# Activation-engine schedule: the pixel regrouping calls and the helper that copies the projected keys

A Trainium2 kernel in raw Bass, reviewed for correctness before it was run.

## The reference

~~~python
import numpy as np
import jax
import jax.numpy as jnp
def _softmax(x, axis=-1):
    return jax.nn.softmax(x, axis=axis)
def _gelu(x):
    return jax.nn.gelu(x, approximate=True)
def _silu(x):
    return jax.nn.silu(x)
def _sigmoid(x):
    return jax.nn.sigmoid(x)
def _layernorm(x, axis=-1, eps=1e-05):
    m = jnp.mean(x, axis=axis, keepdims=True)
    v = jnp.var(x, axis=axis, keepdims=True)
    return (x - m) / jnp.sqrt(v + eps)
def _scatter_add(tgt, idx, src, axis=0):
    return tgt.at[idx].add(src)
def _segment_sum(src, seg, n):
    return jax.ops.segment_sum(src, seg, n)
kernel_name = 'mk_vit_tower_d1_tok_img256_r4_731083'
def setup_inputs(seed: int=0):
    np.random.seed(seed)
    _w = jnp.asarray
    def _rec_inputs():
        import jax
        import jax.numpy as jnp
        _rk = jax.random.key(seed)
        x = -0.0003702 + 0.999946 * jax.random.normal(jax.random.fold_in(_rk, 1), (64, 1, 224, 224), jnp.float32)
        return x
    x = _rec_inputs()
    def _L0_tok_setup():
        import jax, jax.numpy as jnp
        import numpy as np
        PH, PW = (64, 25)
        SH, SW = (64, 12)
        def _unfold(x, ph, pw, sh, sw):
            B, C, H, W = x.shape
            nh = (H - ph) // sh + 1
            nw = (W - pw) // sw + 1
            rows = jnp.arange(nh)[:, None] * sh + jnp.arange(ph)[None, :]
            cols = jnp.arange(nw)[:, None] * sw + jnp.arange(pw)[None, :]
            p = x[:, :, rows, :]
            p = p[:, :, :, :, cols]
            p = jnp.transpose(p, (0, 2, 4, 1, 3, 5))
            return p.reshape(B, nh * nw, C * ph * pw)
        key = jax.random.key(seed)
        kx, kw = jax.random.split(key, 2)
        x = jax.random.normal(kx, (64, 1, 64, 1000), dtype=jnp.float32)
        in_dim = 1 * PH * PW
        weight = jax.random.normal(kw, (in_dim, 64), dtype=jnp.float32) / np.sqrt(in_dim).astype(np.float32)
        bias = jnp.zeros((64,), dtype=jnp.float32)
        return {'x': x, 'weight': weight, 'bias': bias}
    _L0_tok_all = _L0_tok_setup()
    _L0_tok_in = {k: v for k, v in _L0_tok_all.items() if k in ('weight', 'bias')}
    del _L0_tok_all
    def _L0_attn_setup():
        import jax, jax.numpy as jnp
        import numpy as np
        B, N, C, H = (4, 256, 64, 8)
        HD = C // H
        BN_EPS = 1e-05
        key = jax.random.key(seed)
        ks = jax.random.split(key, 6)
        def w(k, shape, sc=0.02):
            return jax.random.normal(k, shape, jnp.float32) * sc
        return {'x': jax.random.normal(ks[0], (B, N, C), jnp.float32), 'w_qkv': w(ks[1], (3 * C, C)), 'b_qkv': jnp.zeros((3 * C,), jnp.float32), 'w_proj': w(ks[2], (C, C)), 'b_proj': jnp.zeros((C,), jnp.float32), 'scale': jnp.float32(HD ** (-0.5)), 'riem_scale': jnp.float32(HD ** (-0.5)), 'grassman_scale': jnp.float32(HD ** (-0.5)), 'bn_gamma': jnp.ones((3 * H,), jnp.float32), 'bn_beta': jnp.zeros((3 * H,), jnp.float32), 'bn_mean': jnp.zeros((3 * H,), jnp.float32), 'bn_var': jnp.ones((3 * H,), jnp.float32), 'conv_w': w(ks[3], (H, 3 * H)), 'conv_b': jnp.zeros((H,), jnp.float32)}
    _L0_attn_all = _L0_attn_setup()
    _L0_attn_in = {k: v for k, v in _L0_attn_all.items() if k in ('w_qkv', 'b_qkv', 'w_proj', 'b_proj', 'scale', 'riem_scale', 'grassman_scale', 'bn_gamma', 'bn_beta', 'bn_mean', 'bn_var', 'conv_w', 'conv_b')}
    del _L0_attn_all
    def _L0_ffn_setup():
        import jax, jax.numpy as jnp
        import numpy as np
        E, D, H, TOP_K = (6, 64, 64, 2)
        ROUTER_H = D // 2
        key = jax.random.key(seed)
        ks = jax.random.split(key, 12)
        s = 1.0 / np.sqrt(D)
        sh = 1.0 / np.sqrt(H)
        sr = 1.0 / np.sqrt(ROUTER_H)
        return {'features': jax.random.normal(ks[0], (8, 1024, D), dtype=jnp.float32), 'router_w1': jax.random.uniform(ks[1], (D, ROUTER_H), jnp.float32, -s, s), 'router_b1': jnp.zeros((ROUTER_H,), jnp.float32), 'router_w2': jax.random.uniform(ks[2], (ROUTER_H, E), jnp.float32, -sr, sr), 'router_b2': jnp.zeros((E,), jnp.float32), 'expert_w1': jax.random.uniform(ks[3], (E, D, H), jnp.float32, -s, s), 'expert_b1': jnp.zeros((E, H), jnp.float32), 'expert_w2': jax.random.uniform(ks[4], (E, H, H), jnp.float32, -sh, sh), 'expert_b2': jnp.zeros((E, H), jnp.float32), 'expert_w3': jax.random.uniform(ks[5], (E, H, D), jnp.float32, -sh, sh), 'expert_b3': jnp.zeros((E, D), jnp.float32)}
    _L0_ffn_all = _L0_ffn_setup()
    _L0_ffn_in = {k: v for k, v in _L0_ffn_all.items() if k in ('router_w1', 'router_b1', 'router_w2', 'router_b2', 'expert_w1', 'expert_b1', 'expert_w2', 'expert_b2', 'expert_w3', 'expert_b3')}
    del _L0_ffn_all
    return {'x': x, 'L0_tok_weight': _L0_tok_in['weight'], 'L0_tok_bias': _L0_tok_in['bias'], 'L0_attn_w_qkv': _L0_attn_in['w_qkv'], 'L0_attn_b_qkv': _L0_attn_in['b_qkv'], 'L0_attn_w_proj': _L0_attn_in['w_proj'], 'L0_attn_b_proj': _L0_attn_in['b_proj'], 'L0_attn_scale': _L0_attn_in['scale'], 'L0_attn_riem_scale': _L0_attn_in['riem_scale'], 'L0_attn_grassman_scale': _L0_attn_in['grassman_scale'], 'L0_attn_bn_gamma': _L0_attn_in['bn_gamma'], 'L0_attn_bn_beta': _L0_attn_in['bn_beta'], 'L0_attn_bn_mean': _L0_attn_in['bn_mean'], 'L0_attn_bn_var': _L0_attn_in['bn_var'], 'L0_attn_conv_w': _L0_attn_in['conv_w'], 'L0_attn_conv_b': _L0_attn_in['conv_b'], 'L0_ffn_router_w1': _L0_ffn_in['router_w1'], 'L0_ffn_router_b1': _L0_ffn_in['router_b1'], 'L0_ffn_router_w2': _L0_ffn_in['router_w2'], 'L0_ffn_router_b2': _L0_ffn_in['router_b2'], 'L0_ffn_expert_w1': _L0_ffn_in['expert_w1'], 'L0_ffn_expert_b1': _L0_ffn_in['expert_b1'], 'L0_ffn_expert_w2': _L0_ffn_in['expert_w2'], 'L0_ffn_expert_b2': _L0_ffn_in['expert_b2'], 'L0_ffn_expert_w3': _L0_ffn_in['expert_w3'], 'L0_ffn_expert_b3': _L0_ffn_in['expert_b3']}
def reference(x, L0_tok_weight, L0_tok_bias, L0_attn_w_qkv, L0_attn_b_qkv, L0_attn_w_proj, L0_attn_b_proj, L0_attn_scale, L0_attn_riem_scale, L0_attn_grassman_scale, L0_attn_bn_gamma, L0_attn_bn_beta, L0_attn_bn_mean, L0_attn_bn_var, L0_attn_conv_w, L0_attn_conv_b, L0_ffn_router_w1, L0_ffn_router_b1, L0_ffn_router_w2, L0_ffn_router_b2, L0_ffn_expert_w1, L0_ffn_expert_b1, L0_ffn_expert_w2, L0_ffn_expert_b2, L0_ffn_expert_w3, L0_ffn_expert_b3):
    import jax
    import jax.numpy as jnp
    def _L0_tok_ref(x, weight, bias):
        import jax, jax.numpy as jnp
        import numpy as np
        PH, PW = (64, 25)
        SH, SW = (64, 12)
        def _unfold(x, ph, pw, sh, sw):
            B, C, H, W = x.shape
            nh = (H - ph) // sh + 1
            nw = (W - pw) // sw + 1
            rows = jnp.arange(nh)[:, None] * sh + jnp.arange(ph)[None, :]
            cols = jnp.arange(nw)[:, None] * sw + jnp.arange(pw)[None, :]
            p = x[:, :, rows, :]
            p = p[:, :, :, :, cols]
            p = jnp.transpose(p, (0, 2, 4, 1, 3, 5))
            return p.reshape(B, nh * nw, C * ph * pw)
        p = _unfold(x, PH, PW, SH, SW)
        return jax.nn.gelu(jnp.einsum('bnk,kd->bnd', p, weight) + bias, approximate=False)
    def _L0_attn_ref(x, w_qkv, b_qkv, w_proj, b_proj, scale, riem_scale, grassman_scale, bn_gamma, bn_beta, bn_mean, bn_var, conv_w, conv_b):
        import jax, jax.numpy as jnp
        import numpy as np
        B, N, C, H = (4, 256, 64, 8)
        HD = C // H
        BN_EPS = 1e-05
        b, n, c = x.shape
        h, hd = (H, c // H)
        qkv = (x @ w_qkv.T + b_qkv).reshape(b, n, 3, h, hd).transpose(2, 0, 3, 1, 4)
        q, k, v = (qkv[0], qkv[1], qkv[2])
        qgr, _ = jnp.linalg.qr(q)
        kgr, _ = jnp.linalg.qr(k)
        attn_grass = jnp.einsum('bhnd,bhmd->bhnm', qgr, kgr) ** 2 * grassman_scale
        dots = jnp.einsum('bhnd,bhmd->bhnm', q, k)
        attn_eucl = dots * scale
        attn_riem = dots ** 2 * riem_scale
        a = jnp.concatenate([attn_eucl, attn_riem, attn_grass], axis=1)
        inv = (bn_gamma * jax.lax.rsqrt(bn_var + BN_EPS))[:, None, None]
        a = (a - bn_mean[:, None, None]) * inv + bn_beta[:, None, None]
        a = jnp.einsum('oc,bcnm->bonm', conv_w, a) + conv_b[None, :, None, None]
        a = jax.nn.softmax(a, axis=-1)
        out = jnp.einsum('bhnm,bhmd->bhnd', a, v)
        out = out.transpose(0, 2, 1, 3).reshape(b, n, c)
        return out @ w_proj.T + b_proj
    def _L0_ffn_ref(features, router_w1, router_b1, router_w2, router_b2, expert_w1, expert_b1, expert_w2, expert_b2, expert_w3, expert_b3):
        import jax, jax.numpy as jnp
        import numpy as np
        E, D, H, TOP_K = (6, 64, 64, 2)
        ROUTER_H = D // 2
        rh = jax.nn.relu(features @ router_w1 + router_b1)
        expert_logits = jax.nn.softmax(rh @ router_w2 + router_b2, axis=-1)
        top_w, top_i = jax.lax.top_k(expert_logits, TOP_K)
        routing_weights = jax.nn.softmax(top_w, axis=-1)
        h1 = jax.nn.relu(jnp.einsum('bsd,edh->bseh', features, expert_w1) + expert_b1)
        h2 = jax.nn.relu(jnp.einsum('bseh,ehf->bsef', h1, expert_w2) + expert_b2)
        expert_out = jnp.einsum('bsef,efo->bseo', h2, expert_w3) + expert_b3
        sel = jnp.take_along_axis(expert_out, top_i[:, :, :, None], axis=2)
        combined = jnp.sum(sel * routing_weights[..., None], axis=2)
        return combined
    h = _L0_tok_ref(x, L0_tok_weight, L0_tok_bias)
    h = h + _L0_attn_ref(_layernorm(h, axis=-1), L0_attn_w_qkv, L0_attn_b_qkv, L0_attn_w_proj, L0_attn_b_proj, L0_attn_scale, L0_attn_riem_scale, L0_attn_grassman_scale, L0_attn_bn_gamma, L0_attn_bn_beta, L0_attn_bn_mean, L0_attn_bn_var, L0_attn_conv_w, L0_attn_conv_b)
    h = h + _L0_ffn_ref(_layernorm(h, axis=-1), L0_ffn_router_w1, L0_ffn_router_b1, L0_ffn_router_w2, L0_ffn_router_b2, L0_ffn_expert_w1, L0_ffn_expert_b1, L0_ffn_expert_w2, L0_ffn_expert_b2, L0_ffn_expert_w3, L0_ffn_expert_b3)
    return h
_drawn_inputs = setup_inputs
def setup_inputs(seed=0):
    import zlib
    import numpy as np
    out = dict(_drawn_inputs(seed))
    spreads = {'L0_tok_bias': (0.0, 0.1),
     'L0_attn_b_qkv': (0.0, 0.1),
     'L0_attn_b_proj': (0.0, 0.1),
     'L0_attn_bn_gamma': (1.0, 0.6),
     'L0_attn_bn_beta': (0.0, 0.8),
     'L0_attn_bn_mean': (0.0, 0.8),
     'L0_attn_bn_var': (1.0, 0.6),
     'L0_attn_conv_b': (0.0, 0.8),
     'L0_ffn_router_b1': (0.0, 0.1),
     'L0_ffn_router_b2': (0.0, 0.1),
     'L0_ffn_expert_b1': (0.0, 0.463),
     'L0_ffn_expert_b2': (0.0, 0.1),
     'L0_ffn_expert_b3': (0.0, 0.1)}
    factors = {'L0_attn_w_qkv': 4.177, 'L0_attn_conv_w': 8.0}
    for name, (base, spread) in spreads.items():
        noise = np.random.default_rng([zlib.crc32(name.encode()), seed]).standard_normal(out[name].shape)
        drawn = base * np.exp(spread * noise) if base else spread * noise
        out[name] = jnp.asarray(drawn.astype(out[name].dtype))
    for name, factor in factors.items():
        out[name] = (out[name] * factor).astype(out[name].dtype)
    return out
~~~

## The kernel before

This version read memory that it had not written, or went out of bounds:

~~~text
RuntimeError: Attempt to read data for sbuf tensor pixels1 (id: 31) accessed memory that's uninitialized
~~~

Parts that the change does not touch are left out, as marked.

~~~python
from contextlib import ExitStack
import concourse.bass as bass
from concourse import mybir
B, IMG = 64, 224
PH, PW, SH, SW = 64, 25, 64, 12
NH = (IMG - PH) // SH + 1
NW = (IMG - PW) // SW + 1
N = NH * NW
C, H = 64, 8
D = C // H
E, RH = 6, 32
EPS = 1e-5
PAIRS = B // 2
COLS = PAIRS * N
GROUPS = 4
GP = PAIRS // GROUPS
GN = GP * N
NC4 = 4
NI = 13
HI = H * NI
XW = SW * (NW - 1) + PW
SP = GP // 2
SN = SP * N
STEPS = 2 * GROUPS
STRIPS = SP * NH
PER = NW + 2
RAWS, ROWS = 3, 3
XG = STRIPS * PER * SW
HS = STRIPS // 2
EN = HS * NW
DVE_PHASES = (8, 8, 8, 8, 8, 8, 8, 4)
WO = (PW + 1) // 2
TOK = WO * C
TT = 2 * N
T2 = PAIRS // 2
BP = PAIRS // 2
BT = T2 // 2
EW = 2 * E
ROUTE_LOGITS = 3
ROUTE_TOP = ROUTE_LOGITS + 3 + 3 * (E - 1) + 2
ROUTE_ALL = ROUTE_TOP + 9
# ... lines 42 to 51 left out
COL, NCOLS = _columns()
VEC = {n: i for i, n in enumerate(
# ... lines 54 to 56 left out
def vit_tower_kernel(nc, x, wpack, out):
    f32 = mybir.dt.float32
    f32r = mybir.dt.float32r
    ALU = mybir.AluOpType
    ACT = mybir.ActivationFunctionType
    AX = mybir.AxisListType.X
    ds = bass.ds
    with ExitStack() as ctx:
        def sb(name, shape, dtype=f32):
            return ctx.enter_context(nc.sbuf_tensor(name, shape, dtype))
        bank = [ctx.enter_context(nc.psum_tensor(f"bank{i}", [128, 512], f32)) for i in range(8)]
        W = sb("weights", [128, NCOLS - TOK])
# ... lines 69 to 83 left out
        KBD = sb("kbd", [128, PAIRS * 4 * N])
        VBD = sb("vbd", [128, PAIRS * H * 2 * (D + 1)])
# ... lines 86 to 138 left out
        NR = 2 * E * BT
# ... lines 140 to 142 left out
        S = {n: ctx.enter_context(nc.semaphore(n)) for n in """
# ... lines 144 to 168 left out
            a = (2 * (g % 2) + half) * GN
            return xhl[:, a:a + GN]
        def slot(buf, g):
            return buf[:, (g % 2) * GN:(g % 2 + 1) * GN]
        def to_phases(eng, copy, e, lo, hi, done):
            eng.wait_ge(S[f"pix{e}"], 16 * 6)
            eng.wait_ge(S["raw_pads"], 1)
            if e >= ROWS:
                eng.wait_ge(S["embed"], e - ROWS + 1)
            src = raw(e).rearrange("p (a j u) -> p u a j", a=STRIPS, j=PER)
            copy(phases(e)[:, lo:hi], src[:, lo:hi]).then_inc(S[done], 1)
        def norm_parts(buf, g, tag=""):
            a = (GROUPS * (tag == "2") + g) * 8
            return buf[:, a:a + 8]
        @block.sync
        def _(sp):
            for par in range(2):
                for r in range(2):
                    sp.dma_start(taps[64 * r:64 * r + 64, par * TOK:(par + 1) * TOK],
                                 wpack[64 * par:64 * par + 64, 0:TOK]).then_inc(S["w_embed"], 16)
            for e in range(STEPS):
                if e >= RAWS:
                    sp.wait_ge(S["sort_v"], e - RAWS + 1)
                    sp.wait_ge(S["sort_a"], e - RAWS + 1)
                dst = raw(e).rearrange("p (a c) -> p a c", a=STRIPS)
                for s in range(2):
                    b0 = s * PAIRS + e * SP
                    src = x[b0:b0 + SP, 0, 0:2 * SH, 0:XW].rearrange("b r c -> r b c")
                    sp.dma_start(dst[:, HS * s:HS * s + SP, 0:XW], src).then_inc(S[f"pix{e}"], 16)
                    for r in range(2):
                        src = x[b0 + 2 * r:b0 + 2 * r + 2, 0, 2 * SH:3 * SH, 0:XW].rearrange("b r c -> r b c")
                        sp.dma_start(dst[64 * r:64 * r + 64, HS * s + SP:HS * s + HS, 0:XW], src).then_inc(S[f"pix{e}"], 16)
                if e == 1:
                    sp.dma_start(W[:, :], wpack[:, TOK:NCOLS]).then_inc(S["w_rest"], 16)
            for g in range(GROUPS):
                sp.wait_ge(S["tiles_out"], g + 1)
                tiles = osb[0:TT, g * 4 * 2 * C:(g + 1) * 4 * 2 * C].rearrange("p (t h c) -> p h t c", h=2, c=C)
                for half in range(2):
                    r0 = half * COLS + g * GN
                    sp.dma_start(outf[r0:r0 + GN, :].rearrange("(t p) c -> p t c", p=TT),
                                 tiles[:, half]).then_inc(S["stored"], 16)
            sp.wait_ge(S["stored"], 16 * 2 * GROUPS)
        @block.gpsimd
        def _(pool):
            pool.memset(pixels_sb[0][:, :].rearrange("p (a c) -> p a c", c=PER * SW)[:, :, XW:], 0.0).then_inc(S["raw_pads"], 1)
            pool.memset(minus_half[:, :], -0.5).then_inc(S["half_s"], 1)
            pool.memset(VBD[:, :], 0.0).then_inc(S["zero_vbd"], 1)
            for u in range(2):
                pool.memset(pr[u][:, :], 0.0).then_inc(S["pads"], 1)
                pool.memset(on[u][:, :], 0.0).then_inc(S["pads"], 1)
            pool.memset(q_sb[:, COLS:COLS + 4], 0.0).then_inc(S["pads"], 1)
            pool.wait_ge(S["pads"], 5)
            for half in range(2):
                pool.wait_ge(S["zero_vbd"], 1 + half)
                pool.memset(vbd[64 * half:64 * half + N, :, :, half, D:D + 1], 1.0).then_inc(S["zero_vbd"], 1)
            pool.wait_ge(S["zero_vbd"], 3)
            pool.memset(KBD[:, :], 0.0).then_inc(S["zero_kbd"], 1)
            pool.wait_ge(S["zero_kbd"], 1)
            pool.wait_ge(S["half_s"], 1)
            pool.wait_ge(S["prep"], 1)
            pool.tensor_tensor(mixc[0:HI, 3:6], mixc[0:HI, 0:3], minus_half[0:HI, 0:3], ALU.pow).then_inc(S["prep_pow"], 1)
            pool.wait_ge(S["prep_pow"], 1)
            def inverse_std(g, tag=""):
                pool.wait_ge(S[f"eps{tag}_s"], g + 1)
                pool.tensor_tensor(norm_parts(rstd, g, tag), norm_parts(var_eps, g, tag), minus_half[0:TT, 0:8],
                                   ALU.pow).then_inc(S[f"pow{tag}_s"], 1)
                pool.wait_ge(S[f"pow{tag}_s"], g + 1)
            def pivot_roots(b):
                pool.wait_ge(S["pivots"], b + 1)
                pool.tensor_tensor(small[:, 32:64], small[:, 0:32], minus_half[:, :], ALU.pow).then_inc(S["qr_pow"], 1)
            def first_eight(b):
                for k, src in enumerate((q_sb, k_sb)):
                    for g in (2 * b, 2 * b + 1):
                        pool.wait_ge(S["qk"[k] + "_done"], g + 1)
                    if b == 1:
                        pool.wait_ge(S["atop_mm"], 1)
                    pool.tensor_copy(atop[:, :].rearrange("p (n a k) -> p a n k", n=D, k=2)[:, :, :, k],
                                     src[:, b * 2 * GN:(b + 1) * 2 * GN].rearrange("p (a n) -> p a n", n=N)[:, :, 0:D])\
                        .then_inc(S["atop_cp"], 1)
            def keys(b):
                for g in (2 * b, 2 * b + 1):
                    pool.wait_ge(S["k_done"], g + 1)
                    for half in range(2):
                        if g + half > 0:
                            pool.wait_ge(S["kbd_k"], 2 * g + half)
                        pool.tensor_copy(kbd[64 * half:64 * half + 64, g * GP:(g + 1) * GP, half, 0, :],
                                         k_sb[64 * half:64 * half + 64, gcols(g)]
                                         .rearrange("p (a n) -> p a n", n=N)).then_inc(S["kbd_k"], 1)
            def block_queries(s, u, wait):
                if wait:
                    pool.wait_ge(S["dots"], 2 * s - 2)
                qv = q_sb[:, ds(s * N, NC4 * NI)].rearrange("p (c i) -> p c i", i=NI)
                pool.tensor_tensor(qbd[u][:, :].rearrange("p (c h i) -> p c h i", c=NC4, h=H),
                                   qv.unsqueeze(2).to_broadcast([128, NC4, H, NI]),
                                   w("headmask").unsqueeze(1).unsqueeze(3).to_broadcast([128, NC4, H, NI]),
                                   ALU.mult).then_inc(S["qbd_ready"], 1)
            inverse_std(0)
            inverse_std(1)
            first_eight(0)
            pool.wait_ge(S["atop_cp"], 2)
            keys(0)
            pool.wait_ge(S["kbd_k"], GROUPS)
            pool.wait_ge(S["sort_v"], STEPS)
            pool.wait_ge(S["sort_a"], STEPS)
            pool.memset(bdm, 0.0).then_inc(S["zero_bdm"], 1)
            pool.wait_ge(S["zero_bdm"], 1)
            inverse_std(2)
            pivot_roots(0)
            inverse_std(3)
            first_eight(1)
            pool.wait_ge(S["atop_cp"], 4)
            keys(1)
            pool.wait_ge(S["kbd_k"], 2 * GROUPS)
            pool.wait_ge(S["w_rest"], 16)
            for s in range(PAIRS):
                block_queries(s, s % 2, s >= 2)
                if s == 7:
                    pivot_roots(1)
                elif s == 9:
                    pool.tensor_copy(erows[:, :].rearrange("p (e c) -> p e c", e=EW),
                                     w("erow", 2 * EW).unsqueeze(2).to_broadcast([2 * EW, EW, C])).then_inc(S["erows_done"], 1)
                    pool.tensor_copy(w1h[:, :], w("w1")).then_inc(S["w1h_done"], 1)
                    pool.wait_ge(S["w1h_done"], 1)
                    pool.tensor_tensor(w1l[:, :], w("w1"), w1h[:, :].bitcast(f32), ALU.subtract).then_inc(S["w1l_done"], 1)
                    pool.wait_ge(S["erows_done"], 1)
                    pool.wait_ge(S["w1l_done"], 1)
                elif s == 25:
                    inverse_std(0, "2")
                    inverse_std(1, "2")
            inverse_std(2, "2")
            inverse_std(3, "2")
        def pairs(eng, step, lo, hi):
            assert (hi - lo) % 2 == 0 and lo % 2 == 0
            with eng.Fori(0, (hi - lo) // 2) as i:
                for u in range(2):
                    step(2 * i + (lo + u), u, True)
        @block.scalar
        def _(act):
            def squares_ln(g):
                act.wait_ge(S["cen_mm"], g + 1)
                if g >= 2:
                    act.wait_ge(S["var_mm"], g - 1)
                nc.scalar.activation(slot(sq, g), bank[2][:, 0:GN], ACT.Square).then_inc(S["sq_done"], 1)
            def squares_ln2(g):
                act.wait_ge(S["xc2_done"], g + 1)
                if g >= 2:
                    act.wait_ge(S["var2_mm"], g - 1)
                nc.scalar.activation(slot(sq, g), slot(xc, g), ACT.Square).then_inc(S["sq2_done"], 1)
            def center(g):
                if g >= 2:
                    act.wait_ge(S["xn_done"], g - 1)
                nc.scalar.activation(slot(xc, g), bank[2][:, 0:GN], ACT.Copy).then_inc(S["xc_done"], 1)
            def act_copy(dst, src):
                return nc.scalar.activation(dst, src, ACT.Copy)
            def sort(e):
                to_phases(act, act_copy, e, DVE_PHASES[e], SW, "sort_a")
            def gelu(g):
                act.wait_ge(S["w_rest"], 16)
                act.wait_ge(S["embed"], 2 * g + 2)
                for r in range(2):
                    src = bank[r][:, 0:2 * EN].rearrange("p (e a j) -> p e a j", e=2, j=NW)
                    dst = h_sb[:, gcols(g)].rearrange("p (e a i j) -> p e a i j", e=2, a=SP, i=NH)
                    nc.scalar.activation(dst[:, :, :, r, :], src[:, :, 0:SP, :], ACT.Gelu,
                                         bias=vec("tok_bias")).then_inc(S["gelu_done"], 1)
                    nc.scalar.activation(dst[:, :, 2 * r:2 * r + 2, 2, :], src[:, :, SP:HS, :], ACT.Gelu,
                                         bias=vec("tok_bias")).then_inc(S["gelu_done"], 1)
            def queries(g):
                act.wait_ge(S["q_mm"], g + 1)
                nc.scalar.activation(q_sb[:, gcols(g)], bank[4][:, 0:GN], ACT.Identity,
                                     bias=vec("bq")).then_inc(S["q_done"], 1)
            def keys(g):
                act.wait_ge(S["k_mm"], g + 1)
                nc.scalar.activation(k_sb[:, gcols(g)], bank[5][:, 0:GN], ACT.Identity,
                                     bias=vec("bk")).then_inc(S["k_done"], 1)
            def value_tokens(t):
                act.wait_ge(S["zero_vbd"], 3)
                act.wait_ge(S["v_mm"], t + 1)
                for half in range(2):
                    r = slice(64 * half, 64 * half + N)
                    nc.scalar.activation(vbd[r, 2 * t:2 * t + 2, :, half, 0:D],
                                         bank[6][r, 0:2 * C].rearrange("p (a h d) -> p a h d", a=2, d=D),
                                         ACT.Copy).then_inc(S["v_tok_done"], 1)
            def qk_tokens(t):
                act.wait_ge(S["tok_tr"], t + 1)
                if t >= 2:
                    act.wait_ge(S["gram_mm"], t - 1)
                nc.scalar.activation(qk_tok[t % 2], bank[4 + t % 2][0:N, :], ACT.Copy).then_inc(S["qk_tok_done"], 1)
            def gram_out(t):
                act.wait_ge(S["gram_mm"], t + 1)
                if t == BT:
                    act.wait_ge(S["g_mm"], 1)
                nc.scalar.activation(gram_rows(t), gram_bank(), ACT.Copy).then_inc(S["gs_done"], 1)
            def grass_keys(b):
                for g in (2 * b, 2 * b + 1):
                    act.wait_ge(S["kp_mm"], g + 1)
                    for half in range(2):
                        r = slice(64 * half, 64 * half + 64)
                        nc.scalar.activation(kbd[r, g * GP:(g + 1) * GP, half, 1, :],
                                             bank[2 + 4 * b + g % 2][r, 0:GN].rearrange("p (a n) -> p a n", n=N),
                                             ACT.Copy).then_inc(S["kp_done"], 1)
                        sort(0)
            sort(1)
            sort(2)
            gelu(0)
            sort(3)
            squares_ln(0)
            center(0)
            sort(4)
            queries(0)
            gelu(1)
            squares_ln(1)
            center(1)
            for t in range(4):
                value_tokens(t)
            queries(1)
            sort(5)
            for t in range(4, BT):
                value_tokens(t)
            sort(6)
            sort(7)
            gelu(2)
            squares_ln(2)
            center(2)
            queries(2)
            keys(2)
            for t in range(BT, BT + 3):
                qk_tokens(t)
                value_tokens(t)
                if t > BT:
                    gram_out(t - 1)
            gelu(3)
            squares_ln(3)
            center(3)
            qk_tokens(BT + 3)
            value_tokens(BT + 3)
            gram_out(BT + 2)
            gram_out(BT + 3)
            queries(3)
            keys(3)
            for t in range(BT + 4, T2):
                qk_tokens(t)
                value_tokens(t)
                if t > BT + 4:
                    gram_out(t - 1)
            gram_out(T2 - 1)
            grass_keys(0)
            def squares(s, u, wait):
                if wait:
                    act.wait_ge(S["mix"], s - 1)
                for b in range(2):
                    act.wait_ge(S["dots"], 2 * s + (b + 1))
                    src = bank[b][0:HI, 0:8 * N].rearrange("p (a k n) -> p a k n", a=4, k=2)
                    e = er[u][0:HI, 4 * b * N:4 * (b + 1) * N].rearrange("p (a n) -> p a n", a=4)
                    r = er[u][0:HI, (8 + 8 * b) * N:(16 + 8 * b) * N]
                    nc.scalar.activation(e, src[:, :, 0, :], ACT.Copy).then_inc(S["sq3"], 1)
                    nc.scalar.activation(r, bank[b][0:HI, 0:8 * N], ACT.Square).then_inc(S["sq3"], 1)
            def exponentials(s, u, wait):
                act.wait_ge(S["sub_s"], s + 1)
                if wait:
                    act.wait_ge(S["tr_s"], s - 1)
                dst = pr[u][:, :].rearrange("p (c g n) -> p (c g) n", g=2, n=64)[:, :, 0:N]
                nc.scalar.activation(dst, tb[u][0:HI, :].rearrange("p (a n) -> p a n", n=N),
                                     ACT.Exp).then_inc(S["exp_s"], 1)
            def heads_out(s):
                act.wait_ge(S["ot_s"], s + 1)
                nc.scalar.activation(n_sb[:, ds(s * N, N)], bank[5][:, 0:N], ACT.Identity,
                                     bias=vec("bv")).then_inc(S["o_done"], 1)
            def step(s, u, steady=False):
                if steady or 2 <= s < PAIRS + 2:
                    exponentials(s - 2, u, steady or s >= 4)
                if steady or s < PAIRS:
                    squares(s, u, steady or s >= 2)
                if steady or s >= 4:
                    heads_out(s - 4)
            def x_high(g):
                act.wait_ge(S["xn2_done"], g + 1)
                if g >= 2:
                    act.wait_ge(S["l1"], 6 * (g - 1))
                for half in range(2):
                    r = slice(64 * half, 64 * half + 64)
                    nc.scalar.activation(x_parts(g, half)[r], q_sb[r, gcols(g)], ACT.Copy).then_inc(S["x_high"], 1)
            def router_hidden(b):
                for g in (2 * b, 2 * b + 1):
                    act.wait_ge(S["rh_mm"], g + 1)
                    nc.scalar.activation(slot(rh, g)[0:2 * RH], bank[6 + g % 2][0:2 * RH, 0:GN], ACT.Relu,
                                         bias=vec("br1", 2 * RH)).then_inc(S["rh_done"], 1)
            def router_logits(b):
                for g in (2 * b, 2 * b + 1):
                    act.wait_ge(S["lg_mm"], g + 1)
                    if g >= 2:
                        act.wait_ge(S["lt_mm"], 1)
                    nc.scalar.activation(slot(lg, g)[0:2 * E], bank[6 + g % 2][0:2 * E, 0:GN], ACT.Identity,
                                         bias=vec("br2", 2 * E)).then_inc(S["lg_done"], 1)
            def router_exp(b, k):
                act.wait_ge(S["route"], b * ROUTE_ALL + (ROUTE_LOGITS, ROUTE_TOP)[k])
                nc.scalar.activation(rt[(1, 5)[k]][0:TT, :], rt[(0, 4)[k]][0:TT, :], ACT.Exp).then_inc(S["route_exp"], 1)
            def weights_out(b):
                for g in (2 * b, 2 * b + 1):
                    act.wait_ge(S["wt_mm"], g + 1)
                    if g >= 2:
                        act.wait_ge(S["third"], 3 * (g - 1))
                    nc.scalar.activation(slot(wt, g), bank[6 + g % 2][0:2 * EW, 0:GN],
                                         ACT.Copy).then_inc(S["wt_done"], 1)
            def expert_part(n, j):
                if j < 3:
                    m = 3 * n + j
                    act.wait_ge(S["l1"], m + 1)
                    if m >= 2:
                        act.wait_ge(S["l2"], m - 1)
                    nc.scalar.activation(h1[m % 2], bank[m % 2][:, 0:GN], ACT.Relu,
                                         bias=vec(f"b1_{j}")).then_inc(S["h1_done"], 1)
                if j >= 1:
                    m = 3 * n + j - 1
                    act.wait_ge(S["l2"], m + 1)
                    if n >= 4:
                        act.wait_ge(S["third"], 3 * (n // 2 - 1))
                    nc.scalar.activation(h2[n % 4][:, (j - 1) * GN:j * GN], bank[2 + m % 2][:, 0:GN], ACT.Relu,
                                         bias=vec(f"b2_{j - 1}")).then_inc(S["h2_done"], 1)
            def tiles_out(g):
                act.wait_ge(S["out_tr"], g + 1)
                nc.scalar.activation(osb[0:TT, g * 8 * C:(g + 1) * 8 * C], output_bank(g)[0:TT, 0:8 * C],
                                     ACT.Copy).then_inc(S["tiles_out"], 1)
            for s in range(6):
                step(s, s % 2)
            pairs(act, step, 6, 14)
            grass_keys(1)
            pairs(act, step, 14, 20)
            for s in range(20, PAIRS + 4):
                step(s, s % 2)
                if s == 21:
                    squares_ln2(0)
                    squares_ln2(1)
                elif s == 26:
                    x_high(0)
                    x_high(1)
                    router_hidden(0)
                elif s == 27:
                    router_logits(0)
                elif s == 28:
                    router_exp(0, 0)
                elif s == 30:
                    router_exp(0, 1)
                elif s == 32:
                    weights_out(0)
                elif s == PAIRS + 2:
                    for j in range(4):
                        expert_part(0, j)
            for n in range(1, 8):
                for j in range(4):
                    expert_part(n, j)
                    if (n, j) == (1, 1):
                        squares_ln2(2)
                        squares_ln2(3)
                    elif (n, j) == (2, 3):
                        x_high(2)
                        router_hidden(1)
                    elif (n, j) == (3, 2):
                        x_high(3)
                    elif (n, j) in ((3, 1), (5, 1)):
                        tiles_out(n // 2 - 1)
                    elif (n, j) == (3, 0):
                        router_logits(1)
                    elif (n, j) == (4, 0):
                        router_exp(1, 0)
                    elif (n, j) == (4, 3):
                        router_exp(1, 1)
                    elif (n, j) == (6, 0):
                        weights_out(1)
            tiles_out(2)
            tiles_out(3)
        @block.vector
        def _(dve):
            count = {}
            def link(ins, name):
                count[name] = count.get(name, 0) + 1
                ins.then_inc(S[name], 1)
                dve.wait_ge(S[name], count[name])
            def sort(e):
                to_phases(dve, nc.vector.tensor_copy, e, 0, DVE_PHASES[e], "sort_v")
            def center2(g):
                dve.wait_ge(S["cen2_mm"], g + 1)
                if g >= 2:
                    dve.wait_ge(S["xn2_done"], g - 1)
                nc.vector.tensor_copy(slot(xc, g), bank[6 + g % 2][:, 0:GN]).then_inc(S["xc2_done"], 1)
            def variance_eps(g, var_bank, tag=""):
                dve.wait_ge(S[f"var{tag}_mm"], g + 1)
                nc.vector.tensor_scalar(norm_parts(var_eps, g, tag), bank[var_bank][0:TT, 500:508], EPS, None,
                                        ALU.add).then_inc(S[f"eps{tag}_s"], 1)
            def scale_ln(g):
                dve.wait_ge(S["bc_mm"], g + 1)
                dve.wait_ge(S["xc_done"], g + 1)
                nc.vector.tensor_tensor(n_sb[:, gcols(g)], slot(xc, g), bank[3][:, 0:GN], ALU.mult).then_inc(S["xn_done"], 1)
            def scale_ln2(g):
                dve.wait_ge(S["bc2_mm"], g + 1)
                dve.wait_ge(S["xc2_done"], g + 1)
                nc.vector.tensor_tensor(q_sb[:, gcols(g)], slot(xc, g), bank[6 + g % 2][:, 0:GN], ALU.mult)\
                    .then_inc(S["xn2_done"], 1)
            def keys(g):
                dve.wait_ge(S["k_mm"], g + 1)
                nc.vector.tensor_scalar(k_sb[:, gcols(g)], bank[5][:, 0:GN], vec("bk"), None, ALU.add).then_inc(S["k_done"], 1)
            def qk_tokens(t):
# ... lines 570 to 576 left out
            A = aug.rearrange("p (h d c) -> p h d c", h=4, d=D)
# ... lines 578 to 639 left out
            def q_times_k(b):
# ... lines 641 to 643 left out
                J = D // 2
# ... lines 645 to 659 left out
            def block_m(b):
# ... lines 661 to 665 left out
                for g in range(2):
                    for half in range(2):
                        r = slice(64 * half, 64 * half + 64)
                        dst = bdm[r, g * GP * 128:(g + 1) * GP * 128].rearrange("p (a c) -> p a c", c=128)
                        nc.vector.tensor_tensor(dst[:, :, 64 * half:64 * half + 64].rearrange("p a (h c) -> p a h c", c=D),
                                                z[r, g * GP:(g + 1) * GP, :].unsqueeze(2).to_broadcast([64, GP, H, D]),
                                                w("headmask")[r].unsqueeze(1).unsqueeze(3).to_broadcast([64, GP, H, D]),
                                                ALU.mult).then_inc(S["bd_done"], 1)
            sort(0)
            sort(1)
            sort(2)
            dve.wait_ge(S["w_rest"], 16)
            link(nc.vector.tensor_scalar(mixc[0:HI, 0:3], vec("var_0", HI, 3), EPS, None, ALU.add), "prep")
# ... lines 679 to 683 left out
            for k in range(3):
                cw = w("conv", HI)[:, k * HI:(k + 1) * HI]
                link(nc.vector.tensor_scalar(convw[0:HI, k * HI:(k + 1) * HI], cw, mixc[0:HI, 9 + k:10 + k], None, ALU.mult),
                     "prep")
            sort(3)
            dve.wait_ge(S["cvec_mm"], 1)
            nc.vector.tensor_tensor(mixc[0:HI, 15:16], bank[7][0:HI, 508:509], vec("conv_b", HI), ALU.add).then_inc(S["cvec"], 1)
            variance_eps(0, 3)
            sort(4)
            scale_ln(0)
            keys(0)
# ... lines 695 to 702 left out
            gram_out(2)
            sort(5)
            keys(1)
            gram_out(3)
            qk_tokens(4)
            qk_tokens(5)
            gram_out(4)
            sort(6)
            qk_tokens(6)
            gram_out(5)
            qk_tokens(7)
            gram_out(6)
            gram_out(7)
            sort(7)
            qr_load(0)
            for j in range(D - 1):
# ... lines 719 to 1309 left out
def _pack(np, f):
    P = np.zeros((128, NCOLS), np.float32)
# ... lines 1312 to 1320 left out
    V = at("vec")
# ... lines 1322 to 1372 left out
def kernel(**inputs):
# ... lines 1374 to 1380 left out
    x = nc.dram_tensor("in_x_dram", (B, 1, IMG, IMG), f32, kind="ExternalInput").ap()
    wp = nc.dram_tensor("in_w_dram", (128, NCOLS), f32, kind="ExternalInput").ap()
    out = nc.dram_tensor("out_0_dram", (B, N, C), f32, kind="ExternalOutput").ap()
# ... lines 1384 to 1387 left out
~~~

## The change

Each embedding step's raw image strips are regrouped into twelve column phases. The vector engine copies the first `DVE_PHASES[e]` phases and the activation engine copies the rest. The change makes the activation engine regroup step 0 at the start of its stream, ahead of steps 1 and 2, and leaves `grass_keys` with only its copies from PSUM into `kbd`. Every step's phases should then be fully written, in step order, before the embedding matmuls read them.

~~~diff
--- before.py
+++ after.py
@@ -365,9 +365,9 @@
                         r = slice(64 * half, 64 * half + 64)
                         nc.scalar.activation(kbd[r, g * GP:(g + 1) * GP, half, 1, :],
                                              bank[2 + 4 * b + g % 2][r, 0:GN].rearrange("p (a n) -> p a n", n=N),
                                              ACT.Copy).then_inc(S["kp_done"], 1)
-                        sort(0)
+            sort(0)
             sort(1)
             sort(2)
             gelu(0)
             sort(3)
~~~

## The check

The check is the build for the chip, then a run in the instruction-level simulator with its race detector on. The run must end, and the outputs must be finite and agree with the reference within bounds. The ways it can end:

A. it passes
B. a data race: two accesses to the same memory (SBUF, PSUM or DRAM) that nothing orders, a PSUM bank conflict among them
C. a semaphore race: a wait that different increments can meet, or an increment or clear that is not ordered with a wait and can change what the wait sees
D. deadlock or hang: instructions wait on each other for ever, whether the build finds the cycle, the simulator stops, or the run times out
E. NaN or inf turns up in an output or on the way
F. wrong values: finite, but they differ from the reference by more than the check allows
G. a read of memory that was never written or still holds another tile's data, or an access out of bounds
H. the build refuses the kernel: no space, an operand or instruction that the hardware rules do not allow, or a check of the builder such as low-precision accumulation
I. the chip stops the program with an error

## The review, before the run

**Effect of the edit.** Before, the activation stream opened with `sort(1)`. `sort(0)` ran only inside `grass_keys`, once per half and group. The first `sort_a` increment therefore came from step 1, while phases 8 to 11 of step 0 were still unwritten. A tensor-engine wait of the form `sort_a >= 1` would release the step 0 matmuls onto unwritten memory. Now `sort(0)` through `sort(7)` each run once, in order.

**`sort_a` counts.** There is one increment per call, so 8 in total, and the value `e + 1` now means step `e` is done.
- SP waits `sort_a >= e - RAWS + 1` before refilling a raw slot. For e=3 that is 1, which is now step 0, the real previous user of that slot.
- The pool's `wait_ge(S["sort_a"], STEPS)` before `memset(bdm)` needs 8, and 8 arrive before `grass_keys(0)`. The old order gave only 7 by then, so that wait would have hung.

**Which tensor `pixels1` is (least trusted place).** The reported read was of `pixels1`, and only `pixels_sb[0]` has its pads cleared.
- XW = 12·16 + 25 = 217 and PER·SW = 228, so columns 217 to 227 come only from the memset. The copies with u ≥ 1 read them at j = 18.
- If `pixels_sb` held one tensor per raw slot, slot 1 would still have unwritten pads and the same error would return.
- The code points the other way. The memset rearranges all of `pixels_sb[0][:, :]` by `c=PER * SW` and leaves the strip count open, whereas views of a single slot say `a=STRIPS`.
- One `raw_pads` increment serves every step. That fits `pixels_sb[0]` as the whole ring of three raw slots and `pixels_sb[1]` as the phase ring.
- On that reading, the missing step 0 phases explain the old message exactly. The definitions of `raw` and `phases` are hidden, so this is inferred.

**Raw data coverage.** Per half, one DMA fills 4 strips on 128 partitions, and two more fill strips 4 and 5 on 64 partitions each. That makes 6 DMAs per step, matching `16 * 6` on that step's own `pix{e}`. Later DMAs write only `0:XW`, so the pads survive.

**Phase buffers.** The vector engine writes `0:DVE_PHASES[e]` and the activation engine writes from there to SW, so the two are disjoint and cover all 12. For e=7 the split is 4 and 8. Reuse waits `embed >= e - ROWS + 1`, which is 1 for e=3. Safe.

**Deadlock in the early schedule.** `sort(0)` needs only the `pix0` loads and the pool's first instruction. `gelu(0)` needs `embed >= 2` and `w_rest`; SP issues the latter after the e=1 loads with no sort wait ahead of it. `sort(3)` needs `embed >= 1`. The vector engine runs sorts 0 to 2 before its `w_rest` wait. No cycle is visible, although the tensor-engine order is hidden.

**`grass_keys`.** It keeps two `kp_done` increments per group. Banks 2 and 3 serve b=0 and banks 6 and 7 serve b=1. `kbd` is zeroed earlier in pool order than `bdm`, which the projected-key matmuls appear to need. Removing the extra sorts also removes late writes into phase memory.

**Pool initialisation.** `zero_vbd` reaches 1 + 2 = 3, as `value_tokens` expects. `pads` reaches 2 + 2 + 1 = 5. Safe.

**Shapes and numerics.** The copy has three free dimensions (u, 12, 19), the same operand form as the other steps. `gelu` maps strips 0 to 3 to patch row r and strips 4 and 5 to patch row 2, which agrees with the DMA layout. No arithmetic changes.

**Residual risk.** The previous run stopped at an uninitialised `pixels1` read, probably near the first embedding step, so later parts of that version may never have executed. QR, attention and routing are largely hidden. The visible waits there, such as `x_high(3)` needing `l1 >= 12` after m = 11 has been consumed, are consistent.

Chances: A 0.68, B 0.06, C 0.02, D 0.05, E 0.01, F 0.06, G 0.10, H 0.01, I 0.01.

Forecast: A

## The result

The version passed the check. It also gave the right result on a Trainium2 chip.

## Why

**What changed in the sequence.** In the version before, `sort(0)` stood inside the `half` loop of `grass_keys`. The activation engine's first regrouping was therefore `sort(1)`. That version was run and stopped on an uninitialised read of `pixels1`. The new version differs only in the place of that call, and it passes the check and gives the right result on the chip. The misplaced call is therefore the cause of the earlier failure.

**Step 0's phases.** `to_phases` splits the copy at `DVE_PHASES[e]`, which is 8 for step 0. The vector engine writes `0:8` and the activation engine writes `8:12`. Without an early `sort(0)`, those last four phases have no writer before `grass_keys`. Now `sort(0)` is the activation engine's first call, and its own waits are met by the six `pix0` loads and the pool's first memset.

**What a `sort_a` value means.** The increment is `.then_inc(S[done], 1)`, with no step number in it. Any wait for the value 1 passes on whichever regrouping finishes first. Before, that was step 1; now it is step 0. The visible example is SP: at e=3 it waits `sort_a >= e - RAWS + 1`, which is 1, before it loads the next strips. The matching wait on the tensor engine is left out, so the exact reader that failed is inferred.

**The total.** `sort(0)` to `sort(7)` give eight increments. The pool needs `wait_ge(S["sort_a"], STEPS)`, also eight, before `memset(bdm, 0.0)`. Deleting the call without moving it would have left seven, and the pool's wait could not have been met (not run). Placing `sort(0)` after `sort(1)` would again let the value 1 stand for the wrong step (not run).

In the old text only seven increments preceded `grass_keys(0)`. If the projected keys depend on `bdm`, the pool's wait would have blocked there too (not run; that dependency is in lines left out).

**Late repeats.** The old call sat in loops of two groups and two halves, in a function called twice. It stood eight times in the activation engine's stream, late: the first of those calls held the eighth increment that the pool waits for, and the other seven came after it. Those writes are gone. Whether `bdm` lies over the pixel buffers is not visible, though the pool's wait before clearing it suggests so.

**Pads.** Loads fill columns `0:217` of each 228-column strip, and the copies for u ≥ 1 at j = 18 read the rest. The single memset of `pixels_sb[0]` is unchanged, and every sort waits for `raw_pads`. Since the run now passes with that memset untouched, missing pads were not the cause.

**Buffer reuse.** From step 3 on, a sort waits `embed >= e - ROWS + 1` before it overwrites phases. Sorts 0 to 2 need no such wait, so moving `sort(0)` to the front adds no new wait on the tensor engine.

**Not settled.** The runs do not show the definitions of `raw` and `phases`, the tensor engine's waits, or most of the QR and routing code. For those parts the evidence is the pass itself, not a line.

## On a chip

A simulator pass leaves open how the engines interleave on a chip, since the Trainium skill's "Trainium Architecture — The Big Picture" says that they run in parallel and synchronise only through semaphores. Here the chip also gave the right result, which covers the timing of that run; nothing shown measures how much margin other timings have.

## The review in hindsight

The forecast was right. The deciding step was reading `sort_a` as a count without step numbers: "The first `sort_a` increment therefore came from step 1, while phases 8 to 11 of step 0 were still unwritten." Together with the eight increments against the pool's `STEPS`, this explains both the old error and the repair.

The pad question was rightly raised as a rival explanation, and the passing run with an unchanged memset closes it.

One flaw is a claim that was firmer than its stated ground. The review says of the old order that it "gave only 7 by then, so that wait would have hung". An eighth increment would have come from inside `grass_keys(0)` if its first `kp_mm` wait could pass. The count alone therefore does not show the hang: it holds only if something keeps the activation engine from reaching that increment, as the projected keys needing `bdm` would, which the review only calls apparent further down. The old version stopped earlier, so that hang was never seen.

## What to carry to other kernels

When a call that increments a counting semaphore moves, list the calls in stream order and check which one supplies each value, not only the total. A counter carries no step number, so a missing or late first call can let the next step's increment release a reader onto unwritten memory. In Python-built kernels, check indentation after an edit: one call moved into a nested loop changes both its time and its number of repeats.
